# A change to a kernel

A Trainium2 kernel in raw Bass. Each change is traced through the code before it is run; then its result is given, and at the end why.

## The inputs

The reference program's inputs, by name, type and shape:

~~~text
x: float32 [500, 256]
src: int32 [16500]
dst: int32 [16500]
edge_attr_128: float32 [16500, 128]
edge_attr_64: float32 [16500, 64]
edge_weight: float32 [16500]
L0_gnn_w1: float32 [256, 64]
L0_gnn_b1: float32 [64]
L0_gnn_kw1: float32 [128, 32]
L0_gnn_kb1: float32 [32]
L0_gnn_kw2: float32 [32, 4160]
L0_gnn_kb2: float32 [4160]
L0_gnn_w2: float32 [64, 256]
L0_gnn_b2: float32 [256]
L0_gnn_g_in: float32 [256]
L0_gnn_be_in: float32 [256]
L0_gnn_m_in: float32 [256]
L0_gnn_v_in: float32 [256]
L0_gnn_g_msg: float32 [64]
L0_gnn_be_msg: float32 [64]
L0_gnn_m_msg: float32 [64]
L0_gnn_v_msg: float32 [64]
L0_gnn_g_upd: float32 [64]
L0_gnn_be_upd: float32 [64]
L0_gnn_m_upd: float32 [64]
L0_gnn_v_upd: float32 [64]
L0_gnn_g_out: float32 [256]
L0_gnn_be_out: float32 [256]
L0_gnn_m_out: float32 [256]
L0_gnn_v_out: float32 [256]
L1_gnn_Wq: float32 [256, 256]
L1_gnn_bq: float32 [256]
L1_gnn_Wk: float32 [256, 256]
L1_gnn_bk: float32 [256]
L1_gnn_Wv: float32 [256, 256]
L1_gnn_bv: float32 [256]
L1_gnn_We: float32 [64, 256]
L1_gnn_be: float32 [256]
L1_gnn_bias: float32 [256]
~~~

## The kernel

This version passes the check below. Parts that the changes do not touch are left out, as marked.

~~~python
import concourse.bass as bass
from concourse import mybir
from contextlib import ExitStack
N, E = 500, 16500
D, DE0, DE1 = 256, 128, 64
H0, KH = 64, 32
HEADS, C = 8, 32
EPS = 1e-5
P = 128
NB, NP = 4, 125
A = 2
STEPS = -(-E // (P * A * 2))
GR = 2 * STEPS
CH = GR * A
EP = CH * P
GE = A * P
BUF1 = 6
STEPS1 = GR // BUF1
PAIRS = BUF1 // 2
BANKS = 3
WIN = 6
WIN1 = 16
R1 = 2 * WIN1
KI = KH + 1
BUF0 = 3
STEPS0 = GR // BUF0
SEGS = 2
SEG = STEPS0 // SEGS
IPS = KI // SEG
XW = KI * WIN
CS = CH * WIN
ROUNDS = -(-N // WIN)
SC = CS // SEGS
PC = 99
NPC = CS // PC
VECS0 = ["g_in", "be_in", "m_in", "v_in", "g_out", "be_out", "m_out", "v_out", "b2"]
VECS1 = ["bq", "bk", "bv", "be", "bias"]
assert N == NB * NP and SC <= 512 and CS % PC == 0 and SEG * SEGS == STEPS0 and BUF0 * STEPS0 == GR and IPS * SEG == KI and A * (XW + WIN) <= 512
F = mybir.dt.float32
FR = mybir.dt.float32r
I32 = mybir.dt.int32
ALU = mybir.AluOpType
ACT = mybir.ActivationFunctionType
AX = mybir.AxisListType.X
class Chain:
    def __init__(self, eng, sem):
        self.eng, self.sem, self.n = eng, sem, 0
    def __call__(self, ins):
        self.n += 1
        ins.then_inc(self.sem, 1)
        return ins
    def wait(self):
        self.eng.wait_ge(self.sem, self.n)
    def link(self, ins):
        self(ins)
        self.wait()
def ds(start, size):
    return bass.ds(start, size)
def normalised(nc, eng, ch, sqrt_in, sqrt_done, tiles, xin, hout, n, ready=None):
    mean, var, rs, tmp, sq = tiles
    ch.link(nc.vector.tensor_reduce(mean[:, :], xin[:, :, :], AX, ALU.add))
    ch.link(nc.vector.tensor_scalar(mean[:, :], mean[:, :], 1.0 / D, None, ALU.mult))
    ch.link(nc.vector.tensor_tensor(hout[:, :, :], xin[:, :, :], mean[:, :].unsqueeze(2).to_broadcast([NP, NB, D]), ALU.subtract))
    ch.link(nc.vector.tensor_tensor(sq[:, :, :], hout[:, :, :], hout[:, :, :], ALU.mult))
    ch.link(nc.vector.tensor_reduce(var[:, :], sq[:, :, :], AX, ALU.add))
    nc.vector.tensor_scalar(var[:, :], var[:, :], 1.0 / D, EPS, ALU.mult, ALU.add).then_inc(sqrt_in, 1)
    eng.wait_ge(sqrt_done, n)
    rsqrt_refined(nc, ch, rs[:, :], var[:, :], tmp[:, :])
    ch.link(nc.vector.tensor_tensor(hout[:, :, :], hout[:, :, :], rs[:, :].unsqueeze(2).to_broadcast([NP, NB, D]), ALU.mult))
    last = nc.vector.tensor_scalar(hout[:, :, :], hout[:, :, :], 0.0, None, ALU.max)
    if ready is None:
        ch.link(last)
    else:
        last.then_inc(ready, 1)
def rsqrt_refined(nc, ch, rs, v, tmp):
    ch.wait()
    ch.link(nc.vector.reciprocal(rs, rs))
    ch.link(nc.vector.tensor_tensor(tmp, rs, rs, ALU.mult))
    ch.link(nc.vector.tensor_tensor(tmp, tmp, v, ALU.mult))
    ch.link(nc.vector.tensor_scalar(tmp, tmp, -0.5, 1.5, ALU.mult, ALU.add))
    ch.link(nc.vector.tensor_tensor(rs, rs, tmp, ALU.mult))
def build(nc, a, out):
    mtab = nc.dram_tensor("mtab", [N, 2 * H0], F, kind="Internal").ap()
    qtab = nc.dram_tensor("qtab", [N, D], F, kind="Internal").ap()
    ktab = nc.dram_tensor("ktab", [N + WIN1, 2 * D], F, kind="Internal").ap()
    vtab = nc.dram_tensor("vtab", [N + WIN1, 2 * D], F, kind="Internal").ap()
    eh_d = nc.dram_tensor("eh_d", [P, GR, GE], F, kind="Internal").ap()
    src_d = nc.dram_tensor("src_d", [EP], F, kind="Internal").ap()
    dst_d = nc.dram_tensor("dst_d", [EP], F, kind="Internal").ap()
    lo_i_d = nc.dram_tensor("lo_i_d", [CH], I32, kind="Internal").ap()
    lo_d = nc.dram_tensor("lo_d", [CH], F, kind="Internal").ap()
    span_d = nc.dram_tensor("span_d", [CH], F, kind="Internal").ap()
    node_d = nc.dram_tensor("node_d", [CS], F, kind="Internal").ap()
    ctx = ExitStack()
    with ctx:
        def sb(name, shape, dt=F, c=ctx):
            return c.enter_context(nc.sbuf_tensor(name, shape, dt))
# ... lines 98 to 100 left out
        psum = ctx.enter_context(nc.psum_tensor("psum", [P, 8, 512], F))
        s.psum = psum
        s.ps = [psum[:, i, :] for i in range(8)]
# ... lines 104 to 124 left out
        s.T = sb("T", [P, KI, H0])
        s.T0 = sb("T0", [KI, H0])
# ... lines 127 to 135 left out
        s.alpha = sb("alpha", [P, CH, HEADS])
        s.Wp = sb("Wp", [P, 2, D], FR)
        s.q_out = ctx.enter_context(nc.semaphore("q_out"))
        s.k_out = ctx.enter_context(nc.semaphore("k_out"))
# ... lines 140 to 142 left out
def stage_nodes0(nc, a, s, mtab, lo_d, lo_i_d, span_d, node_d, src_d, dst_d, ktab, vtab):
    with ExitStack() as ctx:
        def sb(name, shape, dt=F):
            return ctx.enter_context(nc.sbuf_tensor(name, shape, dt))
        def sem(name):
            return ctx.enter_context(nc.semaphore(name))
# ... lines 149 to 259 left out
        def _(pl):
            ch = Chain(pl, pool)
            ch(nc.gpsimd.memset(s.ident[:, :], 0.0))
            ch(nc.gpsimd.iota(s.iota_n[:, :], pattern=[[1, N]], base=0, channel_multiplier=0, allow_small_or_imprecise_dtypes=True))
            ch(nc.gpsimd.iota(s.iota_w[:, :], pattern=[[1, WIN]], base=0, channel_multiplier=0, allow_small_or_imprecise_dtypes=True))
            ch(nc.gpsimd.iota(s.nodeid[:, :], pattern=[[NP, NB]], base=0, channel_multiplier=1, allow_small_or_imprecise_dtypes=True))
            ch(nc.gpsimd.iota(slot_i[:, :], pattern=[[0, 1]], base=0, channel_multiplier=1))
            ch(nc.gpsimd.memset(zero[:, :], 0.0))
            ch.wait()
            ch(nc.gpsimd.affine_select(out=s.ident[:, :], in_=s.ident[:, :], compare_op=ALU.not_equal, fill=1.0,
                                       base=0, pattern=[[-1, P]], channel_multiplier=1))
        @block.vector
        def _(ve):
# ... lines 273 to 302 left out
            ch.link(nc.vector.tensor_tensor(s.h[:, :, :], s.h[:, :, :], cin[:, :].unsqueeze(1).to_broadcast([NP, NB, D]), ALU.add))
            nc.vector.tensor_scalar(s.h[:, :, :], s.h[:, :, :], 0.0, None, ALU.max).then_inc(h_ready, 1)
            ch.link(nc.vector.tensor_tensor(vr[:, 2 * D:], vr[:, 2 * D:], small[:, 0, :], ALU.mult))
            ch.link(nc.vector.tensor_tensor(cmsg[:, :], small[:, 4, :], small[:, 2, :], ALU.subtract))
# ... lines 307 to 340 left out
            ch.link(nc.vector.tensor_copy(Mt[:, :, 0:H0], Mf[:, :, :]))
            nc.vector.tensor_tensor(Mt[:, :, H0:], Mf[:, :, :], Mt[:, :, 0:H0].bitcast(F), ALU.subtract).then_inc(m_ready, 1)
        @block.tensor
        def _(pe):
            pe.wait_ge(pool, 7)
            pe.wait_ge(lox_ready, 1)
            nc.tensor.transpose(s.ps[3][:, 0:STEPS], lox[:, :, :].rearrange("g a r -> g (a r)"), s.ident[0:STEPS, 0:STEPS]).then_inc(wn_done, 1)
            pe.wait_ge(h_ready, 1)
            for k in range(2):
# ... lines 350 to 359 left out
def stage_edges0(nc, a, s, mtab, eh_d):
    with ExitStack() as ctx:
        def sb(name, shape, dt=F):
            return ctx.enter_context(nc.sbuf_tensor(name, shape, dt))
        def sem(name):
            return ctx.enter_context(nc.semaphore(name))
        def each(f, name, *args):
            return [f(f"{name}{u}", *args) for u in range(BUF0)]
# ... lines 368 to 371 left out
        mg = each(sb, "mg", [P, A, 2 * H0], FR)
        hidT = each(sb, "hidT", [KH, GE])
        wh = each(sb, "wh", [P, A, KI])
        wp = each(sb, "wp", [P, 2, A, KI])
        mask = each(sb, "mask", [P, A, WIN])
        X = each(sb, "X", [P, A, 2, KI, WIN], FR)
        Ts = sb("Ts", [P, IPS, H0])
        BT = sb("BT", [P, KI, CS])
        CT = sb("CT", [KI, CS])
        UT = sb("UT", [H0, CS])
        U = sb("U", [PC, NPC, H0])
        sel = sb("sel", [PC, NPC, N])
        ea_in = each(sem, "ea_in")
        eh_out = each(sem, "eh_out")
        mg_in = [[sem(f"mg_in{u}{c}") for c in range(A)] for u in range(BUF0)]
        idx_ready = sem("idx_ready")
        hidT_done = sem("hidT_done")
        hidT_kept = sem("hidT_kept")
# ... lines 390 to 392 left out
        wh_ready = sem("wh_ready")
# ... lines 394 to 396 left out
        bt_kept = sem("bt_kept")
        ts_ready = sem("ts_ready")
        ts_used = sem("ts_used")
        ut_done = sem("ut_done")
        ut_kept = sem("ut_kept")
        u_done = sem("u_done")
        u_kept = sem("u_kept")
        sel_ready = sem("sel_ready")
        upd_done = sem("upd_done")
        round_done = sem("round_done")
        waited = sem("waited0")
        waited_act = sem("waited0_act")
        block = ctx.enter_context(nc.Block())
        FREE = BUF0
        YW = XW + WIN
        def rounds(eng):
            return eng.value_load(s.rounds[0:1, 0:1], min_val=0, max_val=ROUNDS - 1) + 1
        @block.sync
        def _(sp):
            def load(t, u):
                g = t * BUF0 + u
                sp.dma_start(ea[u][:, :, :].rearrange("p a e -> p (a e)"), a["ea"][:, ds(g * (2 * GE), 2 * GE)]).then_inc(ea_in[u], 16)
            def store(r, t, u):
                g = t * BUF0 + u
                sp.wait_ge(eh_ready, r * GR + g + (FREE + 1))
                sp.dma_start(eh_d[:, ds(g, 1), :].rearrange("p g e -> p (g e)"), eh[u][:, :].bitcast(F)).then_inc(eh_out[u], 16)
            with sp.Fori(0, rounds(sp)) as r:
                for u in range(BUF0):
# ... lines 425 to 427 left out
                with sp.Fori(0, STEPS0 - 1) as t:
                    for u in range(BUF0):
                        sp.wait_ge(hidT_done, r * GR + t * BUF0 + u + (FREE + 1))
                        sp.wait_ge(eh_ready, r * GR + t * BUF0 + u + (FREE + 1))
                        load(t + 1, u)
                        store(r, t, u)
                for u in range(BUF0):
                    store(r, STEPS0 - 1, u)
                for u in range(BUF0):
                    sp.wait_ge(eh_out[u], (r + 1) * (16 * STEPS0))
                sp.wait_ge(round_done, r + 1)
        @block.gpsimd
        def _(pl):
            with pl.Fori(0, rounds(pl)) as r:
                with pl.Fori(0, STEPS0) as t:
                    for u in range(BUF0):
                        g = t * BUF0 + u
                        pl.wait_ge(idx_ready, r * GR + g + 1)
                        for c in range(A):
                            pl.wait_ge(bt_done, (r * GR + g) * A + c + 1)
                            pl.sem_inc(waited, 1)
                            pl.indirect_dma_start(mg[u][:, c, :].bitcast(F), None, mtab, bass.IndirectOffsetOnAxis(idx[u][:, c:c + 1], 0))\
                              .then_inc(mg_in[u][c], 16)
        @block.tensor
        def _(pe):
# ... lines 453 to 455 left out
            pe.sem_inc(ts_used, 1)
            def hidden(r, t, u):
                g = t * BUF0 + u
                pe.wait_ge(ea_in[u], (r * STEPS0 + t) * 16 + 16)
                pe.wait_ge(hidT_kept, r * GR + g + 1)
                nc.tensor.matmul(s.ps[3 + u][0:KH, 0:GE], s.kw1[:, :], ea[u][:, 0, :], start=True, stop=True).then_inc(hidT_done, 1)
            def turned(r, t, u):
                g = t * BUF0 + u
                pe.wait_ge(hidT_kept, r * GR + g + (FREE + 1))
                pe.wait_ge(wh_ready, r * GR + g + 1)
                pe.sem_inc(waited, 1)
                for c in range(A):
                    last = nc.tensor.transpose(s.ps[3 + u][:, GE + c * KH:GE + (c + 1) * KH], hidT[u][:, c * P:(c + 1) * P], s.ident[0:KH, 0:KH])
                last.then_inc(hid_done, 1)
            def sums(r, t, u):
                g = t * BUF0 + u
                pe.wait_ge(bt_kept, r * GR + g + 1)
                for c in range(A):
                    pe.wait_ge(mg_in[u][c], (r * STEPS0 + t) * 16 + 16)
                    pe.wait_ge(x_ready, (r * GR + g) * A + c + 1)
                    for part in range(2):
                        nc.tensor.matmul(s.ps[u][:, c * YW:c * YW + XW], mg[u][:, c, :], X[u][:, c, part, :, :].rearrange("p i w -> p (i w)"),
                                         start=(part == 0), stop=(part == 1))
                    nc.tensor.matmul(s.ps[u][0:KI, c * YW + XW:(c + 1) * YW], wh[u][:, c, :], mask[u][:, c, :],
                                     start=True, stop=True).then_inc(bt_done, 1)
            def edges_T(r, n, i, seg, first, last_i):
                for j in range(IPS):
                    last = nc.tensor.matmul(s.ps[6][0:H0, 0:SC], Ts[:, j, :], BT[:, ds(i * IPS + j, 1), ds(seg * SC, SC)].rearrange("p i c -> p (i c)"),
                                            start=(first and j == 0), stop=False)
                last.then_inc(ts_used, 1)
            def step(r, t):
                for u in range(BUF0):
                    turned(r, t + (u + 1) // BUF0, (u + 1) % BUF0)
                    hidden(r, t + (u + 2) // BUF0, (u + 2) % BUF0)
                    sums(r, t, u)
            def apply_T(r, seg, i, start=False):
                pe.wait_ge(ts_ready, (r * SEGS + seg) * SEG + i + 1)
                edges_T(r, None, i, seg, start, None)
            def apply_T0(r, seg):
                nc.tensor.matmul(s.ps[6][0:H0, 0:SC], s.T0[:, :], CT[:, ds(seg * SC, SC)], start=False, stop=True).then_inc(ut_done, 1)
            with pe.Fori(0, rounds(pe)) as r:
                hidden(r, 0, 0)
                turned(r, 0, 0)
                hidden(r, 0, 1)
                with pe.Fori(0, SEG) as t:
                    step(r, t)
                pe.wait_ge(bt_kept, r * GR + SEG * BUF0 + FREE)
                pe.wait_ge(ut_kept, r * SEGS + 1)
                step(r, SEG)
                apply_T(r, 0, 0, True)
                with pe.Fori(1, SEG - 1) as i:
                    step(r, SEG + i)
                    apply_T(r, 0, i)
                turned(r, STEPS0 - 1, 1)
                hidden(r, STEPS0 - 1, 2)
                sums(r, STEPS0 - 1, 0)
                turned(r, STEPS0 - 1, 2)
                sums(r, STEPS0 - 1, 1)
                sums(r, STEPS0 - 1, 2)
                apply_T(r, 0, SEG - 1)
                apply_T0(r, 0)
                pe.wait_ge(bt_kept, r * GR + GR + FREE)
                pe.wait_ge(ut_kept, r * SEGS + 2)
                apply_T(r, 1, 0, True)
                with pe.Fori(1, SEG) as i:
                    apply_T(r, 1, i)
                apply_T0(r, 1)
                pe.wait_ge(ut_kept, r * SEGS + (SEGS + 1))
                pe.sem_inc(waited, 1)
                for j in range(NPC):
                    last = nc.tensor.transpose(s.ps[7][0:PC, j * H0:(j + 1) * H0], UT[:, j:CS:NPC], s.ident[0:H0, 0:H0])
                last.then_inc(u_done, 1)
                pe.wait_ge(u_kept, r + 1)
                pe.wait_ge(sel_ready, r + 1)
                for j in range(NPC):
                    last = nc.tensor.matmul(s.ps[6][0:H0, 0:N], U[:, j, :], sel[:, j, :], start=(j == 0), stop=(j == NPC - 1))
                last.then_inc(upd_done, 1)
                pe.wait_ge(round_done, r + 1)
        @block.scalar
        def _(act):
            act.sem_inc(hidT_kept, FREE)
            act.sem_inc(bt_kept, FREE)
            act.sem_inc(ut_kept, 1)
            def indices(r, t, u):
                for c in range(A):
                    act.wait_ge(mg_in[u][c], (r * STEPS0 + t) * 16)
                nc.scalar.copy(idx[u][:, :], s.src_i[:, ds((t * BUF0 + u) * A, A)]).then_inc(idx_ready, 1)
            def prepare(r, t, u):
                g = t * BUF0 + u
                act.wait_ge(hidT_done, r * GR + g + (FREE + 1))
                act.wait_ge(hid_done, r * GR + g + 1)
                nc.scalar.activation(hidT[u][:, :], s.ps[3 + u][0:KH, 0:GE], ACT.Relu, bias=s.kb1[:, :]).then_inc(hidT_kept, 1)
                act.wait_ge(eh_out[u], (r * STEPS0 + t) * 16)
                act.wait_ge(eh_ready, r * GR + g + 1)
                nc.scalar.activation(eh[u][0:DE1, :], ea[u][0:DE1, 1, :], ACT.Copy)
                nc.scalar.activation(hi[u][DE1:P, :].bitcast(FR), ea[u][DE1:P, 1, :], ACT.Copy).then_inc(hi_ready, 1)
            def keep(r, t, u):
                g = t * BUF0 + u
                act.wait_ge(bt_done, (r * GR + g) * A + (FREE * A + A))
                at = g * (A * WIN)
                for c in range(A):
                    nc.scalar.activation(BT[:, :, ds(at + c * WIN, WIN)], s.ps[u][:, c * YW:c * YW + XW].rearrange("p (i w) -> p i w", w=WIN), ACT.Copy)
                nc.scalar.activation(CT[:, ds(at, A * WIN)].rearrange("p (c w) -> p c w", c=A),
                                     s.ps[u][0:KI, 0:A * YW].rearrange("p (c y) -> p c y", c=A)[:, :, XW:YW], ACT.Copy).then_inc(bt_kept, 1)
            def load_T(r, v, i):
                act.wait_ge(ts_used, (r * SEGS + v) * SEG + i + 1)
                nc.scalar.copy(Ts[:, :, :], s.T[:, ds(i * IPS, IPS), :]).then_inc(ts_ready, 1)
            def keep_UT(r, v):
                act.wait_ge(ut_done, r * SEGS + v + 1)
                nc.scalar.activation(UT[:, ds(v * SC, SC)], s.ps[6][0:H0, 0:SC], ACT.Copy).then_inc(ut_kept, 1)
            def step(r, t):
                for u in range(BUF0):
                    indices(r, t + 1, u)
                    keep(r, t, u)
                    prepare(r, t + 1, u)
            with act.Fori(0, rounds(act)) as r:
                for u in range(BUF0):
                    indices(r, 0, u)
                for u in range(BUF0):
                    prepare(r, 0, u)
                with act.Fori(0, SEG) as t:
                    step(r, t)
                with act.Fori(0, SEG - 1) as i:
                    load_T(r, 0, i)
                    step(r, SEG + i)
                load_T(r, 0, SEG - 1)
                for u in range(BUF0):
                    keep(r, STEPS0 - 1, u)
                keep_UT(r, 0)
                with act.Fori(0, SEG) as i:
                    load_T(r, 1, i)
                keep_UT(r, 1)
                act.wait_ge(u_done, r + 1)
                nc.scalar.activation(U[:, :, :].rearrange("p a j -> p (a j)"), s.ps[7][0:PC, 0:NPC * H0], ACT.Copy).then_inc(u_kept, 1)
                act.wait_ge(round_done, r + 1)
                act.sem_inc(waited_act, 1)
        @block.vector
        def _(ve):
            ve.sem_inc(eh_ready, FREE)
            ve.sem_inc(wh_ready, FREE)
            with ve.Fori(0, rounds(ve)) as r:
                with ve.Fori(0, STEPS0) as t:
                    for u in range(BUF0):
# ... lines 599 to 603 left out
                        nc.vector.tensor_copy(wh[u][:, :, KH], s.w[:, ds(g * A, A)])
                        ve.wait_ge(hid_done, n + (FREE + 1))
                        nc.vector.tensor_tensor(wh[u][:, :, 0:KH], s.ps[3 + u][:, GE:GE + A * KH].rearrange("p (a i) -> p a i", a=A),
                                                s.w[:, ds(g * A, A)].unsqueeze(2).to_broadcast([P, A, KH]), ALU.mult).then_inc(wh_ready, 1)
                        ve.wait_ge(wh_ready, n + (FREE + 1))
                        nc.vector.tensor_copy(wp[u][:, 0, :, :].bitcast(FR), wh[u][:, :, :]).then_inc(wp_ready, 1)
                        ve.wait_ge(hi_ready, n + 1)
                        nc.vector.tensor_tensor(eh[u][DE1:P, :], ea[u][DE1:P, 1, :], hi[u][DE1:P, :], ALU.subtract).then_inc(eh_ready, 1)
                        ve.wait_ge(wp_ready, n * 2 + 1)
                        nc.vector.tensor_tensor(wp[u][:, 1, :, :].bitcast(FR), wh[u][:, :, :], wp[u][:, 0, :, :], ALU.subtract).then_inc(wp_ready, 1)
                        ve.wait_ge(wp_ready, n * 2 + 2)
                        for c in range(A):
                            nc.vector.tensor_tensor(X[u][:, c, :, :, :], wp[u][:, :, c, :].unsqueeze(3).to_broadcast([P, 2, KI, WIN]),
                                                    mask[u][:, c, :].unsqueeze(1).unsqueeze(1).to_broadcast([P, 2, KI, WIN]),
                                                    ALU.mult).then_inc(x_ready, 1)
                for j in range(NPC):
                    last = nc.vector.tensor_scalar(sel[:, j, :], s.iota_n[0:PC, :], s.node[:, j:j + 1], None, ALU.is_equal)
                last.then_inc(sel_ready, 1)
                ve.wait_ge(upd_done, r + 1)
                ve.wait_ge(sel_ready, r + 1)
                nc.vector.tensor_scalar(s.node[:, :], s.node[:, :], float(WIN), None, ALU.add)
                nc.vector.tensor_scalar(s.dl[:, :], s.dl[:, :], float(-WIN), None, ALU.add)
                nc.vector.tensor_tensor(s.updT[:, :], s.ps[6][0:H0, 0:N], s.updT[:, :], ALU.add).then_inc(round_done, 1)
                ve.wait_ge(round_done, r + 1)
def stage_nodes1(nc, a, s, qtab, ktab, src_d, dst_d):
    with ExitStack() as ctx:
        def sb(name, shape, dt=F):
            return ctx.enter_context(nc.sbuf_tensor(name, shape, dt))
        def sem(name):
            return ctx.enter_context(nc.semaphore(name))
# ... lines 634 to 641 left out
        W = sb("Wqkv", [P, 2, 3, D])
# ... lines 643 to 657 left out
        We = sb("We", [P, D])
        we_in = sem("we_in")
        wh_ready = sem("we_hi_ready")
# ... lines 661 to 667 left out
        def _(sp):
            sp.dma_start(vec[:, :, :].rearrange("p a d -> p (a d)"), a["vecs1"].to_broadcast([NP, len(VECS1) * D])).then_inc(vec_in, 16)
            for i, n in enumerate(("Wk", "Wq", "Wv")):
                sp.dma_start(W[:, :, i, :], a[n].rearrange("(k p) j -> p k j", p=P)).then_inc(w_in, 16)
            for half in (slice(0, DE1), slice(DE1, P)):
                sp.dma_start(We[half, :], a["We"]).then_inc(we_in, 16)
            chunks = dst_d.rearrange("(t c e) -> c t e", c=2 * A, e=P)
            for c in range(2 * A):
# ... lines 676 to 683 left out
        def _(act):
            act.activation(updR[:, :], s.updT[:, :], ACT.Relu, bias=s.upd_ab[:, 1:2], scale=s.upd_ab[:, 0:1]).then_inc(upd_ready, 1)
            act.wait_ge(sqrt_in, 1)
            act.activation(s.rs[:, :], s.var[:, :], ACT.Sqrt).then_inc(sqrt_done, 1)
            act.wait_ge(hT_done, 2)
            for k in range(2):
                act.activation(s.hT[:, k, :, :].rearrange("p b n -> p (b n)"), s.ps[2 + k][:, 0:N], ACT.Copy).then_inc(hT_ready, 1)
            act.wait_ge(sum_ready, 1)
            act.activation(s.kparts[:, :, 0, :].bitcast(FR), kf[:, :, :], ACT.Copy).then_inc(hi_ready, 1)
            act.wait_ge(qkv_done, 3)
            act.activation(s.vf[:, :, :].rearrange("p (a b) d -> p a (b d)", a=2), s.psum[0:NP, 0:2, :], ACT.Copy)
# ... lines 695 to 715 left out
        @block.vector
        def _(ve):
            ch = Chain(ve, dve)
            nv = {n: vec[:, i, :] for i, n in enumerate(VECS1)}
            ve.wait_ge(vec_in, 16)
            ch.link(nc.vector.tensor_tensor(kb[:, :], nv["bk"], nv["be"], ALU.add))
            ve.wait_ge(we_in, 32)
            nc.vector.tensor_copy(s.Wp[:, 0, :], We[:, :]).then_inc(wh_ready, 1)
            nc.vector.memset(s.alpha[:, :, :], 0.0)
            ve.wait_ge(wh_ready, 1)
            nc.vector.tensor_tensor(s.Wp[:, 1, :], We[:, :], s.Wp[:, 0, :].bitcast(F), ALU.subtract)
            ve.wait_ge(out0_done, 1)
            for b in range(2):
                ch(nc.vector.tensor_tensor(s.xres[:, 2 * b:2 * b + 2, :], s.ps[b][0:NP, :].rearrange("p (b d) -> p b d", b=2),
                                           s.xres[:, 2 * b:2 * b + 2, :], ALU.add))
            ch.wait()
            normalised(nc, ve, ch, sqrt_in, sqrt_done, (s.mean, s.var, s.rs, s.tmp4, s.sq), s.xres, s.h, 1, h_ready)
            ch.link(nc.vector.tensor_tensor(s.xres[:, :, :], s.xres[:, :, :], nv["bias"].unsqueeze(1).to_broadcast([NP, NB, D]), ALU.add))
            nc.vector.tensor_copy(s.bv[:, :], nv["bv"])
            def with_bias(i, bias, to, ready):
                ve.wait_ge(qkv_done, i + 1)
                nc.vector.tensor_tensor(to.rearrange("p (a b) d -> p a b d", a=2), s.psum[0:NP, (4, 6)[i]:(6, 8)[i], :].rearrange("p a (b d) -> p a b d", b=2),
                                        bias.unsqueeze(1).unsqueeze(1).to_broadcast([NP, 2, 2, D]), ALU.add).then_inc(ready, 1)
            with_bias(0, kb[:, :], kf[:, :, :], sum_ready)
            ve.wait_ge(hi_ready, 1)
            nc.vector.tensor_tensor(s.kparts[:, :, 1, :].bitcast(FR), kf[:, :, :], s.kparts[:, :, 0, :], ALU.subtract).then_inc(k_ready, 1)
            with_bias(1, nv["bq"], s.qf[:, :, :], q_ready)
            ve.wait_ge(q_ready, 1)
            ch.link(nc.vector.tensor_copy(s.QT[:, :, 0, :], s.qf[:, :, :]))
            nc.vector.tensor_tensor(s.QT[:, :, 1, :], s.qf[:, :, :], s.QT[:, :, 0, :].bitcast(F), ALU.subtract)
def stage_scores(nc, a, s, qtab, ktab, vtab, eh_d):
    with ExitStack() as ctx:
        def sb(name, shape, dt=F):
            return ctx.enter_context(nc.sbuf_tensor(name, shape, dt))
        def sem(name):
            return ctx.enter_context(nc.semaphore(name))
        def each(f, name, n, *args):
            return [f(f"{name}{u}", *args) for u in range(n)]
        PE_PAIRS = 2
        PE_Q = [(2 * v + 1, A - 1) for v in range(PE_PAIRS)]
# ... lines 756 to 780 left out
        round_done = sem("round1_done")
        waited = sem("waited1")
        waited_act = sem("waited1_act")
        block = ctx.enter_context(nc.Block())
        FREE = BUF1
        def past(n, depth):
            return n + (FREE + 1 - depth)
        def rounds(eng):
            return eng.value_load(s.rounds1[0:1, 0:1], min_val=0, max_val=N // WIN1) + 1
        def window(eng, t, u, c, ready=None):
            first = eng.value_load(s.start[0:1, ds((t * BUF1 + u) * A + c, 1)], min_val=0, max_val=N)
            if ready is not None:
                eng.wait_ge(key_done, ready)
            row = (u % 2 * A + c) * R1
            eng.dma_start(kw[u // 2][row:row + R1, :].bitcast(F), ktab.rearrange("n (h d) -> (n h) d", h=2)[ds(first * 2, R1), :])\
               .then_inc(kw_in[u], 16)
        @block.sync
        def _(sp):
            sp.wait_ge(s.k_out, 16)
            with sp.Fori(0, rounds(sp)) as r:
                with sp.Fori(0, STEPS1) as t:
                    for v in range(PAIRS):
                        g = t * BUF1 + 2 * v
                        sp.wait_ge(key_done, past(r * GR + g + 1, BUF1))
                        sp.dma_start(eh[v][:, :, :].bitcast(F), eh_d[:, ds(g, 2), :]).then_inc(eh_in[v], 16)
                        for u in (2 * v, 2 * v + 1):
                            window(sp, t, u, 0)
                sp.wait_ge(round_done, r + 1)
# ... lines 809 to 829 left out
        def _(act):
            AHEAD = BUF1 - 2
            def indices(r, t, u):
                act.wait_ge(pr_ready, past(r * GR + t * BUF1 + u, BUF1))
                nc.scalar.copy(idx[u][:, :], s.src_i[:, ds((t * BUF1 + u) * A, A)]).then_inc(idx_ready, 1)
            def windows(r, t, u):
                for c in range(1, A):
                    window(act, t, u, c, past(r * GR + t * BUF1 + u, BUF1))
            def keep_queries(r, t, u):
                g = t * BUF1 + u
                act.wait_ge(q_done, (r * STEPS1 + t) * PE_PAIRS + (u // 2 + PE_PAIRS + 1))
                act.wait_ge(pr_ready, past(r * GR + g, BUF1))
                nc.scalar.activation(qg[u][:, A - 1, :], s.ps[6 + u // 2][:, 0:D], ACT.Copy).then_inc(q_kept, 1)
            def step(r, t, last=False):
                for u in range(BUF1):
                    if not last or u + AHEAD < BUF1:
                        windows(r, t + (u + AHEAD) // BUF1, (u + AHEAD) % BUF1)
                        indices(r, t + (u + AHEAD) // BUF1, (u + AHEAD) % BUF1)
                    if (u, A - 1) in PE_Q:
                        keep_queries(r, t, u)
# ... lines 850 to 867 left out
            def queries(r, t, v):
                n = (r * STEPS1 + t) * PE_PAIRS + v
                pe.wait_ge(oh_ready, n + 1)
                pe.wait_ge(q_kept, n + 1)
                for b in range(NB):
                    for part in range(2):
                        last = nc.tensor.matmul(s.ps[6 + v][:, 0:D], ohT[v][:, b, :], s.QT[:, b, part, :],
                                                start=(b == 0 and part == 0), stop=(b == NB - 1 and part == 1))
                last.then_inc(q_done, 1)
# ... lines 877 to 900 left out
            def masks(r, t, v):
                g = t * BUF1 + 2 * v
                ve.wait_ge(key_done, past(r * GR + g + 1, BUF1))
                nc.vector.tensor_scalar(mt[v][:, :], s.dstb[:, ds(t * PAIRS + v, 1), :].rearrange("p t e -> p (t e)"), s.wn[:, ds(t * PAIRS + v, 1)], None,
                                        ALU.is_equal).then_inc(mt_ready, 1)
            def one_hot(r, t, v):
                ve.wait_ge(q_done, (r * STEPS1 + t) * PE_PAIRS + v + 1)
                nc.vector.tensor_tensor(ohT[v][:, :, :], s.srcb[:, ds(t * PAIRS + v, 1), :].to_broadcast([NP, NB, P]),
                                        s.nodeid[:, :].unsqueeze(2).to_broadcast([NP, NB, P]), ALU.is_equal).then_inc(oh_ready, 1)
            def scores(r, t, u):
                g = t * BUF1 + u
                if (u, A - 1) in PE_Q:
                    ve.wait_ge(qg_in[u], (r * STEPS1 + t) * (16 * (A - 1)) + 16 * (A - 1))
                    ve.wait_ge(q_kept, (r * STEPS1 + t) * PE_PAIRS + (u // 2 + PE_PAIRS + 1))
                else:
                    ve.wait_ge(qg_in[u], (r * STEPS1 + t) * (16 * A) + 16 * A)
                ve.wait_ge(key_done, past(r * GR + g, 0))
                ve.wait_ge(alpha_done, r * GR + g + 1)
                nc.vector.tensor_tensor(pr[u % 2][:, :, :], s.psum[:, u % BANKS * A:(u % BANKS + 1) * A, 0:D], qg[u][:, :, :], ALU.mult).then_inc(pr_ready, 1)
            def add(r, t, u):
                g = t * BUF1 + u
                ve.wait_ge(pr_ready, past(r * GR + g, 0))
                nc.vector.tensor_reduce(part_sum[:, ds(g * A, A), :].rearrange("p a h -> p (a h)"),
                                        pr[u % 2][:, :, :].rearrange("p a (h c) -> p (a h) c", c=C), AX, ALU.add).then_inc(alpha_done, 1)
            def ahead(r, t, v):
                masks(r, t, v)
                if v < PE_PAIRS:
                    one_hot(r, t, v)
            def pair(r, t, v, more=True):
                scores(r, t, 2 * v)
                if more:
                    ahead(r, t + (v + 1) // PAIRS, (v + 1) % PAIRS)
                add(r, t, 2 * v)
                scores(r, t, 2 * v + 1)
                add(r, t, 2 * v + 1)
# ... lines 936 to 948 left out
def stage_values(nc, a, s, vtab, out):
    with ExitStack() as ctx:
        def sb(name, shape, dt=F):
            return ctx.enter_context(nc.sbuf_tensor(name, shape, dt))
        def sem(name):
            return ctx.enter_context(nc.semaphore(name))
        def each(f, name, n, *args):
            return [f(f"{name}{u}", *args) for u in range(n)]
# ... lines 957 to 990 left out
        turned = sem("turned")
# ... lines 992 to 997 left out
        waited = sem("waited2")
        block = ctx.enter_context(nc.Block())
        FREE = BUF1
        HALF = D // 2
        by_head = s.alpha[:, :, :].rearrange("p c h -> p h c")
        first_pad = E // P
        def past(n, depth):
            return n + (FREE + 1 - depth)
        def rounds(eng):
            return eng.value_load(s.rounds1[0:1, 0:1], min_val=0, max_val=N // WIN1) + 1
        def window(eng, r, t, u, c):
            g = t * BUF1 + u
            first = eng.value_load(s.start[0:1, ds(g * A + c, 1)], min_val=0, max_val=N)
            eng.wait_ge(vg_done, past(r * GR + g, BUF1))
            row = (u % 2 * A + c) * R1
            eng.dma_start(vw[u // 2][row:row + R1, :].bitcast(F), vtab.rearrange("n (h d) -> (n h) d", h=2)[ds(first * 2, R1), :])\
               .then_inc(vw_in[u], 16)
        @block.sync
        def _(sp):
            sp.wait_ge(restored, 1)
            with sp.Fori(0, rounds(sp)) as r:
                with sp.Fori(0, STEPS1) as t:
                    for u in range(BUF1):
                        window(sp, r, t, u, 0)
                sp.wait_ge(round_done, r + 1)
            sp.wait_ge(res_ready, 1)
            sp.dma_start(out.rearrange("(b p) d -> p b d", p=NP), res[:, :, :]).then_inc(res_out, 16)
            sp.wait_ge(res_out, 16)
# ... lines 1026 to 1044 left out
        def _(act):
# ... lines 1046 to 1048 left out
            AHEAD = BUF1 - 2
            def step(r, t, last=False):
                for u in range(BUF1):
                    if not last or u + AHEAD < BUF1:
                        for c in range(1, A):
                            window(act, r, t + (u + AHEAD) // BUF1, (u + AHEAD) % BUF1, c)
                    n = r * GR + t * BUF1 + u
                    b = u % BANKS
                    act.wait_ge(pv_ready, past(n, 0))
                    act.wait_ge(sum_done, past(n, BANKS))
                    act.wait_ge(pl_ready, past(n, BANKS))
                    nc.scalar.activation(ph[b][:, :, :], pv[b][:, :, :], ACT.Copy).then_inc(ph_ready, 1)
# ... lines 1061 to 1080 left out
            def values(r, t, u):
                n = r * GR + t * BUF1 + u
                pe.wait_ge(mt_ready, r * STEPS + t * PAIRS + (u // 2 + 1))
                pe.wait_ge(pv_ready, past(n, BANKS))
                pe.wait_ge(vw_in[u], (r * STEPS1 + t) * (16 * A) + 16 * A)
                for c in range(A):
                    row = (u % 2 * A + c) * R1
                    last = nc.tensor.matmul(s.ps[u % BANKS * A + c][:, 0:D], mt[u // 2][row:row + R1, :], vw[u // 2][row:row + R1, :], start=True, stop=True)
                last.then_inc(vg_done, 1)
            def add(r, t, u):
                n = r * GR + t * BUF1 + u
                pe.wait_ge(oh_ready, n + 1)
                for part, ready in ((ph, ph_ready), (pl_, pl_ready)):
                    pe.wait_ge(ready, past(n, 0))
                    for c in range(A):
                        for h in range(2):
                            last = nc.tensor.matmul(s.ps[6 + h][:, 0:N], part[u % BANKS][:, c, h * HALF:(h + 1) * HALF], oh[u % BANKS][:, c, :],
                                                    start=False, stop=False)
                last.then_inc(sum_done, 1)
            def step(r, t, last=False):
                for u in range(BUF1):
                    if not last or u + 2 < BUF1:
                        values(r, t + (u + 2) // BUF1, (u + 2) % BUF1)
                    add(r, t, u)
# ... lines 1105 to 1124 left out
            def masks(r, t, v):
                ve.wait_ge(vg_done, past(r * GR + t * BUF1 + 2 * v + 1, BUF1))
                nc.vector.tensor_scalar(mt[v][:, :], s.dstb[:, ds(t * PAIRS + v, 1), :].rearrange("p t e -> p (t e)"), s.wn[:, ds(t * PAIRS + v, 1)], None,
                                        ALU.is_equal).then_inc(mt_ready, 1)
            def weigh(r, t, u):
                g = t * BUF1 + u
                b = u % BANKS
                ve.wait_ge(vg_done, past(r * GR + g, 0))
                ve.wait_ge(pl_ready, past(r * GR + g, BANKS))
                nc.vector.tensor_tensor(pv[b][:, :, :].rearrange("p a (h c) -> p a h c", c=C),
                                        s.psum[:, b * A:(b + 1) * A, 0:D].rearrange("p a (h c) -> p a h c", c=C),
                                        s.alpha[:, ds(g * A, A), :].unsqueeze(3).to_broadcast([P, A, HEADS, C]),
                                        ALU.mult).then_inc(pv_ready, 1)
            def one_hot(r, t, u):
                g = t * BUF1 + u
                ve.wait_ge(sum_done, past(r * GR + g, BANKS))
                for c in range(A):
                    last = nc.vector.tensor_scalar(oh[u % BANKS][:, c, :], s.iota_n[:, :], s.src_f[:, ds(g * A + c, 1)], None, ALU.is_equal)
                last.then_inc(oh_ready, 1)
            def step(r, t, last=False):
                for u in range(BUF1):
                    weigh(r, t, u)
                    v = u // 2 + 2
                    if u % 2 == 0 and (not last or v < PAIRS):
                        masks(r, t + v // PAIRS, v % PAIRS)
                    one_hot(r, t, u)
# ... lines 1151 to 1180 left out
def kernel(**inputs):
# ... lines 1182 to 1187 left out
    def padded(v, fill):
        return np.pad(v, [(0, 0)] * (v.ndim - 1) + [(0, EP - E)], constant_values=fill)
    def per_chunk(v):
        return np.ascontiguousarray(v.reshape(CH, P).T)
# ... lines 1192 to 1215 left out
    aps = {n: nc.dram_tensor(f"in_{n}", v.shape, mybir.dt.from_np(v.dtype), kind="ExternalInput").ap() for n, v in arrays.items()}
    out = nc.dram_tensor("out", [N, D], F, kind="ExternalOutput").ap()
# ... lines 1218 to 1221 left out
~~~

## The check

Each version is built for the chip and then run in the instruction-level simulator with its race detector on. The run must end, and the outputs must be finite and agree with the reference within bounds. A version can fail by a data race, a semaphore race, a deadlock, NaN or inf, wrong values, a read of memory that it has not written, or a refusal by the build. The simulator fills memory that was never written with NaN and refuses most reads of bytes that still belong to an earlier tile.

## Change 1, to the kernel above

~~~diff
--- before.py
+++ after.py
@@ -24,18 +24,21 @@
 KI = KH + 1
 BUF0 = 3
 STEPS0 = GR // BUF0
-SEGS = 2
-SEG = STEPS0 // SEGS
-IPS = KI // SEG
+SEGMENTS = (11, 7, STEPS0 - 18)
+SEG_START = tuple(sum(SEGMENTS[:v]) for v in range(len(SEGMENTS) + 1))
+SEGS = len(SEGMENTS)
+IPS = (0,) + tuple(-(-KI // n) for n in SEGMENTS[1:])
+IPS_MAX = max(IPS)
 XW = KI * WIN
 CS = CH * WIN
 ROUNDS = -(-N // WIN)
-SC = CS // SEGS
+STEP_COLS = BUF0 * A * WIN
 PC = 99
 NPC = CS // PC
 VECS0 = ["g_in", "be_in", "m_in", "v_in", "g_out", "be_out", "m_out", "v_out", "b2"]
 VECS1 = ["bq", "bk", "bv", "be", "bias"]
-assert N == NB * NP and SC <= 512 and CS % PC == 0 and SEG * SEGS == STEPS0 and BUF0 * STEPS0 == GR and IPS * SEG == KI and A * (XW + WIN) <= 512
+assert N == NB * NP and max(SEGMENTS) * STEP_COLS <= 512 and CS % PC == 0 and BUF0 * STEPS0 == GR and A * (XW + WIN) <= 512
+assert all((n - 1) * ips < KI for n, ips in zip(SEGMENTS, IPS))
 F = mybir.dt.float32
 FR = mybir.dt.float32r
 I32 = mybir.dt.int32
@@ -375,12 +378,12 @@
         wp = each(sb, "wp", [P, 2, A, KI])
         mask = each(sb, "mask", [P, A, WIN])
         X = each(sb, "X", [P, A, 2, KI, WIN], FR)
-        Ts = sb("Ts", [P, IPS, H0])
+        Ts = sb("Ts", [P, IPS_MAX, H0])
         BT = sb("BT", [P, KI, CS])
         CT = sb("CT", [KI, CS])
         UT = sb("UT", [H0, CS])
-        U = sb("U", [PC, NPC, H0])
-        sel = sb("sel", [PC, NPC, N])
+        U = sb("U", [PC, 2, NPC, H0], FR)
+        sel = sb("sel", [PC, NPC, N], FR)
         ea_in = each(sem, "ea_in")
         eh_out = each(sem, "eh_out")
         mg_in = [[sem(f"mg_in{u}{c}") for c in range(A)] for u in range(BUF0)]
@@ -408,6 +411,7 @@
         waited_act = sem("waited0_act")
         block = ctx.enter_context(nc.Block())
         FREE = BUF0
+        LOADS = sum(SEGMENTS[1:])
         YW = XW + WIN
         def rounds(eng):
             return eng.value_load(s.rounds[0:1, 0:1], min_val=0, max_val=ROUNDS - 1) + 1
@@ -478,57 +482,63 @@
                                          start=(part == 0), stop=(part == 1))
                     nc.tensor.matmul(s.ps[u][0:KI, c * YW + XW:(c + 1) * YW], wh[u][:, c, :], mask[u][:, c, :],
                                      start=True, stop=True).then_inc(bt_done, 1)
-            def edges_T(r, n, i, seg, first, last_i):
-                for j in range(IPS):
-                    last = nc.tensor.matmul(s.ps[6][0:H0, 0:SC], Ts[:, j, :], BT[:, ds(i * IPS + j, 1), ds(seg * SC, SC)].rearrange("p i c -> p (i c)"),
-                                            start=(first and j == 0), stop=False)
-                last.then_inc(ts_used, 1)
             def step(r, t):
                 for u in range(BUF0):
                     turned(r, t + (u + 1) // BUF0, (u + 1) % BUF0)
                     hidden(r, t + (u + 2) // BUF0, (u + 2) % BUF0)
                     sums(r, t, u)
-            def apply_T(r, seg, i, start=False):
-                pe.wait_ge(ts_ready, (r * SEGS + seg) * SEG + i + 1)
-                edges_T(r, None, i, seg, start, None)
-            def apply_T0(r, seg):
-                nc.tensor.matmul(s.ps[6][0:H0, 0:SC], s.T0[:, :], CT[:, ds(seg * SC, SC)], start=False, stop=True).then_inc(ut_done, 1)
+            def columns(v):
+                return slice(SEG_START[v] * STEP_COLS, SEG_START[v + 1] * STEP_COLS)
+            def begin_T(r, v):
+                pe.wait_ge(bt_kept, r * GR + (SEG_START[v + 1] * BUF0 + FREE))
+                pe.wait_ge(ut_kept, r * SEGS + (v + 1))
+                pe.sem_inc(waited, 1)
+                nc.tensor.matmul(s.ps[6][0:H0, 0:SEGMENTS[v] * STEP_COLS], s.T0[:, :], CT[:, columns(v)], start=True, stop=False)
+            def apply_T(r, v, i, n, stop=False):
+                pe.wait_ge(ts_ready, r * LOADS + (sum(SEGMENTS[1:v + 1]) + 1) + i)
+                for j in range(n):
+                    last = nc.tensor.matmul(s.ps[6][0:H0, 0:SEGMENTS[v] * STEP_COLS], Ts[:, j, :],
+                                            BT[:, ds(i * IPS[v + 1] + j, 1), columns(v)].rearrange("p i c -> p (i c)"),
+                                            start=False, stop=stop and j == n - 1)
+                last.then_inc(ut_done if stop else ts_used, 1)
             with pe.Fori(0, rounds(pe)) as r:
                 hidden(r, 0, 0)
                 turned(r, 0, 0)
                 hidden(r, 0, 1)
-                with pe.Fori(0, SEG) as t:
+                with pe.Fori(0, SEGMENTS[0]) as t:
                     step(r, t)
-                pe.wait_ge(bt_kept, r * GR + SEG * BUF0 + FREE)
-                pe.wait_ge(ut_kept, r * SEGS + 1)
-                step(r, SEG)
-                apply_T(r, 0, 0, True)
-                with pe.Fori(1, SEG - 1) as i:
-                    step(r, SEG + i)
-                    apply_T(r, 0, i)
-                turned(r, STEPS0 - 1, 1)
-                hidden(r, STEPS0 - 1, 2)
-                sums(r, STEPS0 - 1, 0)
-                turned(r, STEPS0 - 1, 2)
-                sums(r, STEPS0 - 1, 1)
-                sums(r, STEPS0 - 1, 2)
-                apply_T(r, 0, SEG - 1)
-                apply_T0(r, 0)
-                pe.wait_ge(bt_kept, r * GR + GR + FREE)
-                pe.wait_ge(ut_kept, r * SEGS + 2)
-                apply_T(r, 1, 0, True)
-                with pe.Fori(1, SEG) as i:
-                    apply_T(r, 1, i)
-                apply_T0(r, 1)
+                for v in range(SEGS - 1):
+                    steps = SEGMENTS[v + 1]
+                    begin_T(r, v)
+                    with pe.Fori(0, steps - 1) as i:
+                        step(r, SEG_START[v + 1] + i)
+                        apply_T(r, v, i, IPS[v + 1])
+                    if v < SEGS - 2:
+                        step(r, SEG_START[v + 2] - 1)
+                    else:
+                        turned(r, STEPS0 - 1, 1)
+                        hidden(r, STEPS0 - 1, 2)
+                        sums(r, STEPS0 - 1, 0)
+                        turned(r, STEPS0 - 1, 2)
+                        sums(r, STEPS0 - 1, 1)
+                        sums(r, STEPS0 - 1, 2)
+                    apply_T(r, v, steps - 1, KI - (steps - 1) * IPS[v + 1], True)
+                begin_T(r, SEGS - 1)
+                for i in range(KI):
+                    last = nc.tensor.matmul(s.ps[6][0:H0, 0:SEGMENTS[-1] * STEP_COLS], s.T[:, i, :], BT[:, i, columns(SEGS - 1)],
+                                            start=False, stop=(i == KI - 1))
+                last.then_inc(ut_done, 1)
                 pe.wait_ge(ut_kept, r * SEGS + (SEGS + 1))
                 pe.sem_inc(waited, 1)
                 for j in range(NPC):
                     last = nc.tensor.transpose(s.ps[7][0:PC, j * H0:(j + 1) * H0], UT[:, j:CS:NPC], s.ident[0:H0, 0:H0])
                 last.then_inc(u_done, 1)
-                pe.wait_ge(u_kept, r + 1)
                 pe.wait_ge(sel_ready, r + 1)
-                for j in range(NPC):
-                    last = nc.tensor.matmul(s.ps[6][0:H0, 0:N], U[:, j, :], sel[:, j, :], start=(j == 0), stop=(j == NPC - 1))
+                for part in range(2):
+                    pe.wait_ge(u_kept, r * 2 + (part + 1))
+                    for j in range(NPC):
+                        last = nc.tensor.matmul(s.ps[6][0:H0, 0:N], U[:, part, j, :], sel[:, j, :],
+                                                start=(part == 0 and j == 0), stop=(part == 1 and j == NPC - 1))
                 last.then_inc(upd_done, 1)
                 pe.wait_ge(round_done, r + 1)
         @block.scalar
@@ -557,12 +567,16 @@
                     nc.scalar.activation(BT[:, :, ds(at + c * WIN, WIN)], s.ps[u][:, c * YW:c * YW + XW].rearrange("p (i w) -> p i w", w=WIN), ACT.Copy)
                 nc.scalar.activation(CT[:, ds(at, A * WIN)].rearrange("p (c w) -> p c w", c=A),
                                      s.ps[u][0:KI, 0:A * YW].rearrange("p (c y) -> p c y", c=A)[:, :, XW:YW], ACT.Copy).then_inc(bt_kept, 1)
-            def load_T(r, v, i):
-                act.wait_ge(ts_used, (r * SEGS + v) * SEG + i + 1)
-                nc.scalar.copy(Ts[:, :, :], s.T[:, ds(i * IPS, IPS), :]).then_inc(ts_ready, 1)
+            def load_T(r, v, i, n):
+                act.wait_ge(ts_used, r * (LOADS - (SEGS - 1)) + (sum(SEGMENTS[1:v + 1]) - v + 1) + i)
+                if n == IPS[v + 1]:
+                    nc.scalar.copy(Ts[:, 0:n, :], s.T[:, ds(i * n, n), :]).then_inc(ts_ready, 1)
+                else:
+                    nc.scalar.copy(Ts[:, 0:n, :], s.T[:, KI - n:KI, :]).then_inc(ts_ready, 1)
             def keep_UT(r, v):
-                act.wait_ge(ut_done, r * SEGS + v + 1)
-                nc.scalar.activation(UT[:, ds(v * SC, SC)], s.ps[6][0:H0, 0:SC], ACT.Copy).then_inc(ut_kept, 1)
+                act.wait_ge(ut_done, r * SEGS + (v + 1))
+                nc.scalar.activation(UT[:, SEG_START[v] * STEP_COLS:SEG_START[v + 1] * STEP_COLS], s.ps[6][0:H0, 0:SEGMENTS[v] * STEP_COLS],
+                                     ACT.Copy).then_inc(ut_kept, 1)
             def step(r, t):
                 for u in range(BUF0):
                     indices(r, t + 1, u)
@@ -573,20 +587,23 @@
                     indices(r, 0, u)
                 for u in range(BUF0):
                     prepare(r, 0, u)
-                with act.Fori(0, SEG) as t:
+                with act.Fori(0, SEGMENTS[0]) as t:
                     step(r, t)
-                with act.Fori(0, SEG - 1) as i:
-                    load_T(r, 0, i)
-                    step(r, SEG + i)
-                load_T(r, 0, SEG - 1)
-                for u in range(BUF0):
-                    keep(r, STEPS0 - 1, u)
-                keep_UT(r, 0)
-                with act.Fori(0, SEG) as i:
-                    load_T(r, 1, i)
-                keep_UT(r, 1)
+                for v in range(SEGS - 1):
+                    steps = SEGMENTS[v + 1]
+                    with act.Fori(0, steps - 1) as i:
+                        load_T(r, v, i, IPS[v + 1])
+                        step(r, SEG_START[v + 1] + i)
+                    load_T(r, v, steps - 1, KI - (steps - 1) * IPS[v + 1])
+                    if v < SEGS - 2:
+                        step(r, SEG_START[v + 2] - 1)
+                    else:
+                        for u in range(BUF0):
+                            keep(r, STEPS0 - 1, u)
+                    keep_UT(r, v)
+                keep_UT(r, SEGS - 1)
                 act.wait_ge(u_done, r + 1)
-                nc.scalar.activation(U[:, :, :].rearrange("p a j -> p (a j)"), s.ps[7][0:PC, 0:NPC * H0], ACT.Copy).then_inc(u_kept, 1)
+                nc.scalar.activation(U[:, 0, :, :].rearrange("p a j -> p (a j)"), s.ps[7][0:PC, 0:NPC * H0], ACT.Copy).then_inc(u_kept, 1)
                 act.wait_ge(round_done, r + 1)
                 act.sem_inc(waited_act, 1)
         @block.vector
@@ -619,6 +636,9 @@
                 for j in range(NPC):
                     last = nc.vector.tensor_scalar(sel[:, j, :], s.iota_n[0:PC, :], s.node[:, j:j + 1], None, ALU.is_equal)
                 last.then_inc(sel_ready, 1)
+                ve.wait_ge(u_kept, r * 2 + 1)
+                nc.vector.tensor_tensor(U[:, 1, :, :].rearrange("p a j -> p (a j)"), s.ps[7][0:PC, 0:NPC * H0],
+                                        U[:, 0, :, :].rearrange("p a j -> p (a j)").bitcast(F), ALU.subtract).then_inc(u_kept, 1)
                 ve.wait_ge(upd_done, r + 1)
                 ve.wait_ge(sel_ready, r + 1)
                 nc.vector.tensor_scalar(s.node[:, :], s.node[:, :], float(WIN), None, ALU.add)
@@ -719,11 +739,6 @@
             nv = {n: vec[:, i, :] for i, n in enumerate(VECS1)}
             ve.wait_ge(vec_in, 16)
             ch.link(nc.vector.tensor_tensor(kb[:, :], nv["bk"], nv["be"], ALU.add))
-            ve.wait_ge(we_in, 32)
-            nc.vector.tensor_copy(s.Wp[:, 0, :], We[:, :]).then_inc(wh_ready, 1)
-            nc.vector.memset(s.alpha[:, :, :], 0.0)
-            ve.wait_ge(wh_ready, 1)
-            nc.vector.tensor_tensor(s.Wp[:, 1, :], We[:, :], s.Wp[:, 0, :].bitcast(F), ALU.subtract)
             ve.wait_ge(out0_done, 1)
             for b in range(2):
                 ch(nc.vector.tensor_tensor(s.xres[:, 2 * b:2 * b + 2, :], s.ps[b][0:NP, :].rearrange("p (b d) -> p b d", b=2),
@@ -732,6 +747,11 @@
             normalised(nc, ve, ch, sqrt_in, sqrt_done, (s.mean, s.var, s.rs, s.tmp4, s.sq), s.xres, s.h, 1, h_ready)
             ch.link(nc.vector.tensor_tensor(s.xres[:, :, :], s.xres[:, :, :], nv["bias"].unsqueeze(1).to_broadcast([NP, NB, D]), ALU.add))
             nc.vector.tensor_copy(s.bv[:, :], nv["bv"])
+            ve.wait_ge(we_in, 32)
+            nc.vector.tensor_copy(s.Wp[:, 0, :], We[:, :]).then_inc(wh_ready, 1)
+            nc.vector.memset(s.alpha[:, :, :], 0.0)
+            ve.wait_ge(wh_ready, 1)
+            nc.vector.tensor_tensor(s.Wp[:, 1, :], We[:, :], s.Wp[:, 0, :].bitcast(F), ALU.subtract)
             def with_bias(i, bias, to, ready):
                 ve.wait_ge(qkv_done, i + 1)
                 nc.vector.tensor_tensor(to.rearrange("p (a b) d -> p a b d", a=2), s.psum[0:NP, (4, 6)[i]:(6, 8)[i], :].rearrange("p a (b d) -> p a b d", b=2),
~~~

### Trace

1. Hunks in order.
 - Constants: `SEGMENTS`, `SEG_START`, `IPS`, `IPS_MAX`, `STEP_COLS` replace `SEG`, `IPS`, `SC`.
 - Tiles: `Ts` is sized by `IPS_MAX`; `U` gains a part axis and becomes FR; `sel` becomes FR. `LOADS` is added.
 - PE: `begin_T` and a new `apply_T`, a loop over segments on bank 6, semaphores `bt_kept`, `ut_kept`, `ts_ready`, `ts_used`, `ut_done`, `waited`; a two-part update matmul waiting on `u_kept`.
 - ACT: `load_T`, `keep_UT` and the segment loop; `U` part 0.
 - DVE: `U` part 1, from bank 7.
 - stage_nodes1: the `Wp` and `alpha` block moves below `normalised`.

2. Constants. STEPS = 33, GR = 66, CH = 132, STEPS0 = 22, KI = 33, CS = 792. SEGMENTS = (11, 7, 4), SEG_START = (0, 11, 18, 22), STEP_COLS = 36. The widths are 396, 252 and 144, summing to 792, each at most 512. IPS = (0, 5, 9), IPS_MAX = 9. The assert gives 0, 30 and 27, all below 33. The last loads take 33 − 30 = 3 and 33 − 27 = 6 rows. Both asserts hold.

3. `Ts` indices. For v=0, `ds(i * n, n)` with n=5, i=0..5 covers rows 0..29, and `KI - n:KI` covers 30..32. For v=1, n=9, i=0..2 covers 0..26, then 27..32. The reads `i * IPS[v + 1] + j` name the same rows of `BT`. Bounds close. Space grows by 1536 B in `Ts` and 2048 B in `U` per partition; the total cannot be formed, as many tiles are left out.

4. Can `load_T` overwrite `Ts` while the last apply of a segment still reads it? `ts_used` starts at 1 and gains 6 for v=0 and 3 for v=1, which is LOADS − 2 = 9 a round. For v=1, i=0 the wait is 7, already met after apply 5 of v=0. Apply 6 increments only `ut_done`. ACT runs `keep_UT(r, 0)` before that load, and its `act.wait_ge(ut_done, r * SEGS + (v + 1))` orders the overwrite. `ts_ready` wants 1+i for v=0 and 8+i for v=1, 11 a round, matching 7 + 4 loads. Both counts agree.

5. Does interleaving disturb the accumulation in bank 6? `begin_T` has `start=True` over the whole segment width on partitions 0..63. The steps in between write banks 0..5 only. The Trainium skill's PSUM page says the first matmul clears the bits of its own bank and quadrants, so the open group is untouched. The next `begin_T` waits for `ut_kept`, so bank 6 has been copied out. Closed for data; the waits remain to be counted.

6. First `begin_T`, r=0, v=0: `bt_kept` at 33 + 3 = 36, `ut_kept` at 1. `act.sem_inc(ut_kept, 1)` gives the second at once. The first needs `keep(0, 10, 2)`. ACT step 10 runs keep(10,0), prepare(11,0), keep(10,1), prepare(11,1), keep(10,2), then prepare(11,2). PE step 10 issues `hidden` for (10,2), (11,0) and (11,1), so everything before keep(10,2) can run. ACT then stands in prepare(11,2) until PE step 11 issues hidden(11,2). That step follows `begin_T`, which needs nothing past keep(10,2). It proceeds.

7. Segment v=0, loop i=0..5: PE runs step(11+i), then apply i; ACT runs load i, then step(11+i). Load i needs apply i−1, which follows PE step 10+i. ACT's preceding step has supplied the `turned` data that PE step needs, and load 0 is free. A middle trip, i=3: load 3 waits `ts_used` ≥ 4, given by applies 0..2 plus the initial 1. The loop ends with PE having run step 16.

8. Then `v < SEGS - 2` is 0 < 1, so PE runs step(17), apply 6 with stop, and `begin_T(0, 1)`. ACT runs load 6, step(17), `keep_UT(0, 0)`. What does `begin_T(0, 1)` need? `bt_kept` ≥ 54 + 3 = 57, met by keep(17,2). It also needs `ut_kept` ≥ 2, which is the initial 1 plus the increment of `keep_UT(0, 0)`.

9. Can ACT reach `keep_UT(0, 0)`? Its step(17) ends, at u=2, with `indices(r, t + 1, u)`, `keep(r, t, u)`, `prepare(r, t + 1, u)`, so with prepare(18,2), g = 56. That waits `act.wait_ge(hidT_done, r * GR + g + (FREE + 1))`, a value of 60. The preset of `hidT_done` is in a left-out line. The start-up pins it, though: `turned(r, 0, 0)` needs prepare(0,0), which needs the value 4 with only hidden(0,0) issued, so at least 3 is preset. The `FREE + 1` form agrees with 3. Thus 60 needs 57 issues of `hidden`, g = 0..56.

10. How many has PE issued? `step(r, t)` issues hidden(t,2) at u=0, hidden(t+1,0) at u=1, hidden(t+1,1) at u=2. After step(17) the last one is hidden(18,1), g = 55: 56 issues, value 59. hidden(18,2) comes first in step(18), behind `begin_T(0, 1)` in PE program order. PE therefore waits for `ut_kept` = 2, which ACT gives after prepare(18,2), and ACT waits for `hidT_done` = 60, which PE gives after `begin_T(0, 1)`. No other engine increments `ut_kept`, and no printed line outside `hidden` raises `hidT_done`. The cycle is closed on every schedule, in round 0.

11. The last segment differs: after the tail ACT only runs `keep` for step 21, with no `prepare`, so `keep_UT(r, 1)` there would be reachable. The old code avoided the cycle too: its mid-stream `ut_kept` wait was r * SEGS + 1, met by the initial value, and its second one came after all steps.

12. Remaining places. `U` part 1: DVE waits `u_kept` at r*2+1, reads one PSUM operand (bank 7) and one SBUF operand, then raises `u_kept` to r*2+2; PE waits for each part in turn. ACT's bank 7 read precedes DVE's, ordered by the same semaphore, as the bank rule requires. `sel` holds 0 and 1 and both matmul operands are FR. The `Wp` block keeps both of its waits; its consumers are partly left out, and it lies in a later stage.

13. Weighing: no refusal or race shows before step 17 of the first round. There PE and ACT wait on each other with counts 1 of 2 and 59 of 60, whatever the timing. The forecast is a deadlock in stage_edges0 between `begin_T(0, 1)` and `prepare(0, 18, 2)`.

Verdict before the run: it deadlocks (chance of passing: 3 in 100).

### Result

The version deadlocked.

~~~text
DeadlockException: Deadlock detected!
simulate(): machine quiescent with 7 timeline(s) still parked — deadlock:
  Core 0: PE waits for ACT, ACT waits for PE.
  The program has branches, so an instruction said to be still to come may never run.
  Core 0: PE is stuck at I-1017 (EventSemaphore, just before kernel.py:496): ut_kept (Sem148) is 1 and must be >= 2. ACT I-1929 (Activation, kernel.py:578) would add 1, but comes 6 instructions after I-1917, where ACT is stuck; 2 more instructions would add to it.
  Core 0: ACT is stuck at I-1917 (RegisterAlu, just before kernel.py:557): hidT_done (Sem135) is 59 and must be >= 60. PE I-561 (Matmult, kernel.py:465) adds 1 on each pass of its loop, and PE is stuck in that loop at I-1017; 14 more instructions would add to it.
  Core 0: DVE is stuck at I-2242 (TensorTensor, kernel.py:623): hid_done (Sem137) is 58 and must be >= 59. PE I-568 (Matmult, kernel.py:472) adds 1 on each pass of its loop, and PE is stuck in that loop at I-1017; 14 more instructions would add to it.
  Core 0: PL is stuck at I-5234 (FusedRegOps, just before kernel.py:453): idx_ready (Sem134) is 57 and must be >= 58. ACT I-1456 (TensorCopy, kernel.py:552) adds 1 on each pass of its loop, and ACT is stuck in that loop at I-1917; 14 more instructions would add to it.
  Core 0: SP is stuck at I-5224 (FusedRegOps, just before kernel.py:422): eh_ready (Sem139) is 58 and must be >= 59. DVE I-2212 (TensorTensor, kernel.py:628) adds 1 on each pass of its loop, and DVE is stuck in that loop at I-2242; 2 more instructions would add to it.
~~~

## Trying a fix

Steps 8 to 10 found this: PE stands in `begin_T(0, 1)` with `ut_kept` 1 of 2, while ACT stands in `prepare(0, 18, 2)` with `hidT_done` 59 of 60. The repair issues `hidden(r, 18, 2)` first, by putting `begin_T` behind the next segment's first step.

~~~diff
--- before.py
+++ after.py
@@ -510,6 +510,8 @@
                 for v in range(SEGS - 1):
                     steps = SEGMENTS[v + 1]
+                    step(r, SEG_START[v + 1])
                     begin_T(r, v)
-                    with pe.Fori(0, steps - 1) as i:
+                    apply_T(r, v, 0, IPS[v + 1])
+                    with pe.Fori(1, steps - 1) as i:
                         step(r, SEG_START[v + 1] + i)
                         apply_T(r, v, i, IPS[v + 1])
~~~

Step 18 issues the 57th `hidden`, so ACT passes `prepare(0, 18, 2)` and runs `keep_UT(0, 0)` before PE needs `ut_kept` at 2. Peeling the first trip leaves 6 and 3 increments of `ts_used` a round and all load indices unchanged. Later `keep` calls may now raise `bt_kept` beside the wait, but they follow the counted ones and write other columns. The unreached two-part update and the moved `Wp` block remain the main risk. Chance of passing: 84 in 100.

The patched version passed the check.

The run ended with outputs within bounds, so the wait cycle is gone; the patched version was not run on a chip. This is a cure: no wait is loosened or added. It gives up only issuing the `s.T0` matmul ahead of a segment's first step. Moving it for v = 0 was not needed, since that `ut_kept` wait was met already. The two-part update and the moved `Wp` block passed only together with the rest.

## Why change 1 failed

The rule that decides the case follows from the code and the message: an engine's wait needs an increment that can be reached without that engine passing the wait. A chip would likely hang too (not run): the Trainium skill's hang page lists unsatisfiable semaphore waits as a cause.

The old kernel kept the same run-ahead in `prepare`. Its mid-stream wait did not depend on a `keep_UT` of the same round, and its wait for `keep_UT(r, 0)` came after all steps.

The trace in hindsight. The trace's forecast was right. Steps 8 to 10 decided it. Step 7 has one false detail, "ACT's preceding step has supplied the `turned` data that PE step needs". PE step t also issues `turned(t + 1, 0)`, whose `prepare(t + 1, 0)` is in ACT's same step t; it is reachable there, so the conclusion stands. Step 9 inferred the start value of `hidT_done`, whose preset is in a left-out line, from the printed start-up order; 56 + 3 = 59 in the message confirms it. Step 12's consumers of `Wp` were left out; the failing run stopped before that stage, and the patched version ran through it and passed.

To carry over. When a wait for another engine's result is moved into the middle of a software pipeline, list what that engine must finish before its increment, including its run-ahead on the next step, and check that whatever this needs from the waiting engine, directly or through another engine, is issued before the wait.
